# A change to a kernel

A Trainium2 kernel in Tile. Each change is traced through the code before it is run; then its result is given, and at the end why.

## The inputs

From the reference program:

~~~python
kernel_name = 'mk_gnn_preln_d4_gnn_r16_a962d7'
~~~

The reference program's inputs, by name, type and shape:

~~~text
x: float32 [6250, 128]
src: int32 [100000]
dst: int32 [100000]
edge_attr_3: float32 [100000, 3]
L0_gnn_W1: float32 [128, 128]
L0_gnn_b1: float32 [128]
L0_gnn_W2: float32 [128, 128]
L0_gnn_b2: float32 [128]
L2_gnn_W: float32 [128, 128]
L2_gnn_b: float32 [128]
L3_gnn_W1: float32 [131, 128]
L3_gnn_b1: float32 [128]
L3_gnn_W2: float32 [128, 128]
L3_gnn_b2: float32 [128]
L3_gnn_gamma: float32 [128]
L3_gnn_beta: float32 [128]
~~~

## The kernel

This version passes the check below. Parts that the changes do not touch are left out, as marked.

~~~python
from contextlib import ExitStack
import concourse.bass as bass
import concourse.tile as tile
from concourse import mybir
from concourse.masks import make_identity
F32 = mybir.dt.float32
F16 = mybir.dt.float16
I32 = mybir.dt.int32
AF = mybir.ActivationFunctionType
ALU = mybir.AluOpType
AX = mybir.AxisListType
PSUM = bass.MemoryType.PSUM
# ... lines 13 to 16 left out
NC = 49
NP = NC * P
NT = 784
NTR = 782
GT = 16
NG = NT // GT
# ... lines 23 to 27 left out
LAG = 3
# ... lines 29 to 39 left out
SB = 240
# ... lines 41 to 49 left out
AH = 7
ZG = 2 * LAG + 3
EXTRA = 0
PUMP = 1
class Gnn:
# ... lines 55 to 330 left out
        yield
        y = nd.tile([P, P], F32, name="y")
        nc.vector.scalar_tensor_tensor(y, pn, self.rd_dn[:, c:c + 1], self.b2, op0=ALU.mult, op1=ALU.add)
        nc.vector.scalar_tensor_tensor(x, y, 0.0, x, op0=ALU.max, op1=ALU.add)
        self.store_x(3, c, x)
        h = nd.tile([P, P], F32, name="hh")
        yield from self.ln_relu(h, x)
        nc.scalar.dma_start(self.h3[c * P:(c + 1) * P, :], h)
        yield
        pt = self.pn()
        nc.tensor.transpose(pt, h, self.ident)
        yield
        hT = nd.tile([P, P], F32, name="s")
        nc.scalar.copy(hT, pt)
        yield
        pg = self.pn()
        nc.tensor.matmul(pg, hT, self.w31a, start=True, stop=True)
        yield
        gt = nd.tile([P, P], F32, name="v")
        if self.split:
            nc.vector.scalar_tensor_tensor(gt, pg, self.up3, self.b31u, op0=ALU.mult, op1=ALU.add)
            yield
            z = self.zg[:, c, :, :]
            nc.scalar.copy(z[:, 0, :], gt)
            yield
            nc.vector.tensor_sub(z[:, 1, :], gt, z[:, 0, :])
        else:
            nc.vector.tensor_add(gt, pg, self.b31)
        self.store(4, c, gt)
    def fin_mlp(self, c, aT):
        nc, nd = self.nc, self.nd
        x = self.load_x(3, c)
        pn = self.pn()
        nc.tensor.matmul(pn, aT, self.w32, start=True, stop=True)
        s = nd.tile([P, P], F32, name="s")
        h = nd.tile([P, P], F32, name="hh")
        nc.sync.dma_start(h, self.h3[c * P:(c + 1) * P, :])
        nc.vector.tensor_add(s, pn, h)
        y = nd.tile([P, P], F32, name="y")
        nc.vector.scalar_tensor_tensor(y, self.b32, self.deg[:, c:c + 1], s, op0=ALU.mult, op1=ALU.add)
        z = nd.tile([P, P], F32, name="z")
        self.whole(self.layernorm(z, y))
        nc.vector.tensor_mul(z, z, self.gam)
        nc.vector.tensor_add(z, z, self.bet)
        o = nd.tile([P, P], F32, name="o")
        nc.vector.tensor_add(o, z, x)
        nc.scalar.dma_start(self.io["out"][c * P:(c + 1) * P, :], o)
    def fast(self):
        nc, tc, dr = self.nc, self.tc, self.dr
        self.tabs = {k: dr.tile([NP, 2 * P], F16, name=f"tabs{k}") for k in (0, 1, 3)}
        self.amat = [dr.tile([P, NC * SB], F16, name=f"amat{b}") for b in range(XA // SB)]
        with tc.tile_pool(name="node", bufs=NDB) as self.nd, tc.tile_pool(name="zparts", bufs=1) as zp, ExitStack() as ctx:
            xa = zp.tile([P, NC, P], F32, name="xa")
            za = zp.tile([P, NC, 2 * P], F16, name="za")
            zb = [xa[:, c, :].bitcast(F16).rearrange("p (a b) -> p a b", a=2) for c in range(NC)]
            for k, a in enumerate(range(0, NC, 7)):
                (nc.sync if k % 2 else nc.scalar).dma_start(
                    xa[:, a:a + 7, :], self.io["x"][a * P:(a + 7) * P, :].rearrange("(c p) d -> p c d", p=P))
            with tc.tile_pool(name="deg", bufs=1) as dp:
                self.count(dp)
                self.fast_degrees(dp)
                run = self.window_edges(dp)
                mv = self.first_moments(dp, xa)
                self.prep0(dp, mv, xa, za)
                self.window_columns(zp, dp, run)
            za = [za[:, c, :].rearrange("p (a b) -> p a b", a=2) for c in range(NC)]
            self.sum_pools(ctx)
            self.ab, self.blocks = ctx.enter_context(tc.tile_pool(name="amat", bufs=1)).tile([P, 2, NC, SB], F16, name="a"), [None, None]
            self.zp, self.zput = za, zb
            self.windows_and_sum()
            self.route_prep()
            self.mlp_prep()
            self.zp = zb
            self.fast_sum(1, DENSE[1], self.fin_gcn2)
        self.zput = None
        ctx0 = self.ctx.enter_context(ExitStack())
        if True:
            zp = ctx0.enter_context(tc.tile_pool(name="zrows", bufs=1))
            self.zt = zp.tile([P, ZG * GT * P], F32, name="zt")
            k = NC * SB
# ... lines 411 to 417 stand in the diff
                self.sum_pools(ctx)
                for a in range(0, NC, 7):
                    self.nc.sync.dma_start(za[:, a:a + 7, :], self.tabs[3][a * P:(a + 7) * P, :].rearrange("(c p) d -> p c d", p=P))
                self.zp = [za[:, c, :].rearrange("p (a b) -> p a b", a=2) for c in range(NC)]
                self.fast_sum(3, DENSE[2], self.fin_mean)
        self.nd = ctx0.enter_context(tc.tile_pool(name="node", bufs=NDB))
        self.fast_mlp()
        ctx0.close()
    def count(self, tmp):
        nc = self.nc
        HW, B = 14, 112
        lo = tmp.tile([P, NT], I32, name="lo")
        nc.vector.tensor_single_scalar(lo, self.dstT, 15, op=ALU.bitwise_and)
        hi = tmp.tile([P, NT], I32, name="hi")
        nc.vector.tensor_single_scalar(hi, self.dstT, 4, op=ALU.logical_shift_right)
        lof, hif = tmp.tile([P, NT], F16, name="lof"), tmp.tile([P, NT], F16, name="hif")
        nc.vector.tensor_copy(lof, lo)
        hb = tmp.tile([P, NT], I32, name="hb")
        nc.gpsimd.iota(hb, pattern=[[8, NG], [0, GT]], base=-3, channel_multiplier=0)
        nc.vector.tensor_sub(hif, hi, hb)
        num = tmp.tile([P, 16, B], F16, name="num")
        nc.vector.tensor_copy(num, self.iota16[:, :16].unsqueeze(2).to_broadcast([P, 16, B]))
        zero = tmp.tile([P, 512], F16, name="zero")
        nc.gpsimd.memset(zero, 0.0)
        with self.tc.tile_pool(name="psd", bufs=1, space=PSUM) as psd:
            pd = psd.tile([P, 512], F32, name="pd")
            nc.tensor.matmul(pd[:16, :], zero[:, :16], zero, start=True, stop=False, skip_group_check=True)
            for t0 in range(0, NT, B):
                ol = tmp.tile([P, 16, B], F16, name="ol", bufs=3)
                nc.vector.tensor_tensor(ol, lof[:, t0:t0 + B].unsqueeze(1).to_broadcast([P, 16, B]), num, op=ALU.is_equal)
                oh = tmp.tile([P, HW, B], F16, name="ohh", bufs=3)
                nc.vector.tensor_tensor(oh, hif[:, t0:t0 + B].unsqueeze(1).to_broadcast([P, HW, B]), num[:, :HW, :],
                                        op=ALU.is_equal)
                for j in range(B):
                    g = (t0 + j) // GT
                    nc.tensor.matmul(pd[:16, 8 * g:8 * g + HW], ol[:, :, j], oh[:, :, j], start=False,
                                     stop=(t0 + j == NT - 1), skip_group_check=True)
            self.cnt = tmp.tile([16, 8 * NC], F32, name="cnt")
            nc.vector.tensor_copy(self.cnt, pd[:16, 3:3 + 8 * NC])
    def fast_degrees(self, dp):
        nc = self.nc
        sel = dp.tile([16, 240], F32, name="sel")
        nc.gpsimd.memset(sel, 0.0)
        nc.gpsimd.affine_select(out=sel, in_=sel, pattern=[[-1, 240]], compare_op=ALU.not_equal,
                                fill=1.0, base=112, channel_multiplier=1)
        d3 = self.cnt.rearrange("l (c j) -> l c j", j=8)
        pn = self.pn()
        for j in range(8):
            nc.tensor.matmul(pn[:, :NC], sel[:, 112 - 16 * j:240 - 16 * j], d3[:, :, j],
                             start=(j == 0), stop=(j == 7))
        nc.vector.tensor_copy(self.deg, pn[:, :NC])
        self.degrees()
        QW = NW // ST
        pt = self.pn()
        nc.tensor.transpose(pt[:NC, :], self.deg, self.ident)
        dT = dp.tile([NC, P], F32, name="dT")
        nc.vector.tensor_copy(dT, pt[:NC, :])
        dd = self.dr.tile([NC, P], F32, name="degd")
        nc.sync.dma_start(dd, dT)
        dw = dp.tile([ST, QW, WN], F32, name="dw")
        nc.sync.dma_start(dw.rearrange("p k d -> p (k d)"),
                          dd.rearrange("a b -> (a b)")[0:N].rearrange("(p k) -> p k", p=ST))
        cw = dp.tile([ST, QW], F32, name="cw")
        nc.vector.tensor_reduce(cw, dw, axis=AX.X, op=ALU.add)
        cs = dp.tile([ST, QW + 1], F32, name="cs")
        nc.vector.memset(cs[:, 0:1], 0.0)
        for k in range(QW):
            nc.vector.tensor_add(cs[:, k + 1:k + 2], cs[:, k:k + 1], cw[:, k:k + 1])
        before = dp.tile([ST, ST], F32, name="bef")
        nc.gpsimd.memset(before, 1.0)
        nc.gpsimd.affine_select(out=before, in_=before, pattern=[[1, ST]], compare_op=ALU.is_gt,
                                fill=0.0, base=0, channel_multiplier=-1)
        pb = self.pn()
        nc.tensor.matmul(pb[:ST, 0:1], before, cs[:, QW:QW + 1], start=True, stop=True)
        of = dp.tile([ST, QW], F32, name="of")
        nc.vector.tensor_scalar(of, cs[:, :QW], pb[:ST, 0:1], None, op0=ALU.add)
        self.woff = self.cp.tile([ST, QW], I32, name="woff")
        nc.vector.tensor_copy(self.woff, of)
    def window_edges(self, wt):
        QW = NW // ST
# ... lines 498 to 531 left out
    def windows_and_sum(self):
        with self.tc.tile_pool(name="psw", bufs=2, space=PSUM) as self.psw, \
                self.tc.tile_pool(name="woh", bufs=3) as self.wop:
# ... lines 535 to 571 left out
    def load_counts(self, b, i, end=None):
        for h in [end] if end else range(AH, NC + 1, AH):
            self.nc.sync.dma_start(self.ab[:, i, h - AH:h, :].rearrange("p h d -> p (h d)"), self.amat[b][:, (h - AH) * SB:h * SB])
    def sum_pools(self, ctx):
        tc = self.tc
        def pool(name, bufs, **kw):
            return ctx.enter_context(tc.tile_pool(name=name, bufs=bufs, **kw))
# ... lines 579 to 581 left out
    def fast_sum(self, k, X, fin, make=False):
        nc, tc, acc = self.nc, self.tc, self.acc
        ab, rp, op, psa = self.ab, self.rows_p, self.oh_p, self.psa
        with ExitStack() as ctx2:
            ctx2.enter_context(tc.manual_schedule(engines={mybir.EngineType.Pool}))
            state, done, full, live = {"rest": X}, set(), set(), []
            def advance():
                for c in range(NC):
                    s, e = c * P, (c + 1) * P
                    if c not in done and all(b in full for b in range(s // SB, -(-min(e, X) // SB))) and (e <= X or e <= state["rest"]):
                        live.append(fin(c, acc[:, s:e]))
                        done.add(c)
            def pump():
                for f in list(live):
# ... lines 596 to 604 left out
            def dense(b, k2, later):
# ... lines 606 to 609 left out
                for h in range(NC):
# ... lines 611 to 613 left out
                    if later is not None and h % AH == AH - 1:
                        self.load_counts(later, k2, h + 1)
# ... lines 616 to 625 left out
            def gathered():
                upto = X
                for g in range(max(0, (X - 177) // P), NG):
# ... lines 629 to 649 left out
                    state["rest"] = NP if g == NG - 1 else P * g + 80
                    advance()
            it = gathered()
            blocks = self.blocks
            order = [b for b in blocks if b is not None and b * SB < X]
            order += [b for b in range(X // SB) if b not in blocks]
# ... lines 656 to 660 left out
            first = blocks.index(order[0]) if order[0] in blocks else 0
            slot = [(first + n) % 2 for n in range(len(order))]
            def place(n):
                b, i = order[n], slot[n]
                there = blocks[i] == b
                blocks[i] = b
# ... lines 667 to 672 left out
            else:
                for n in range(2):
                    if not place(n):
                        self.load_counts(order[n], slot[n])
# ... lines 677 to 702 left out
    def mlp_prep(self):
# ... lines 704 to 710 left out
        def parts(pool, v, shape, put):
# ... lines 712 to 717 left out
        with self.tc.tile_pool(name="parts", bufs=3) as pool:
            w = pool.tile([3, P], F32, name="wf")
            nc.vector.tensor_scalar(w, self.w31b, self.up3[:3, :], None, op0=ALU.mult)
            parts(pool, w, [3, P], lambda i, h: nc.sync.dma_start(w3[i], h))
            Q = NT // 4
            for a in range(0, NT, Q):
# ... lines 724 to 727 left out
                parts(pool, v, [P, 3, Q], lambda i, h: nc.sync.dma_start(row(self.at3[i]), h))
# ... lines 729 to 731 left out
    def fast_mlp(self):
        nc, tc = self.nc, self.tc
        BF, I16 = mybir.dt.bfloat16, mybir.dt.int16
        with ExitStack() as ctx:
            def pool(name, bufs, **kw):
                return ctx.enter_context(tc.tile_pool(name=name, bufs=bufs, **kw))
# ... lines 738 to 795 left out
            def close(G):
# ... lines 797 to 806 left out
                for c in [g - 1] * (g > 0) + [g] * (g == NG - 1):
# ... lines 808 to 817 left out
            for g in range(NG):
                nxt = load(g + 1) if g + 1 < NG else None
# ... lines 820 to 866 left out
    def route_prep(self):
# ... lines 868 to 884 left out
        with self.tc.tile_pool(name="flat", bufs=1) as fp:
# ... lines 886 to 904 left out
    def fast_route(self):
# ... lines 906 to 908 left out
        with ExitStack() as ctx:
# ... lines 910 to 922 left out
            zs, ohs, slots, made = {}, {}, {}, set()
            def load():
                for t in range(NT):
                    g, j = divmod(t, GT)
                    if j == 0:
                        k = (g - NG) % ZG * GT * P
                        zs[g] = self.zt[:, k:k + GT * P].rearrange("p (j d) -> p j d", j=GT)
                    self.gather(zs[g][:, j, :], self.tab[2], t)
# ... lines 931 to 941 left out
            def rows(g):
# ... lines 943 to 950 left out
                if g + 1 < NG:
# ... lines 952 to 954 left out
                if made[k] is None:
                    made[k] = self.slot_rows(zp, g, k)
            class Item:
                def __init__(self, s, g):
                    self.s, self.g = s, g
            def own_load(it):
                if it.g + 2 < NC:
                    it.xc = rp.tile([P, P], F32, name="xc", bufs=4)
                    nc.sync.dma_start(it.xc, self.xt[it.g + 2])
            def u_load(it):
                it.uw = rp.tile([P, GT // 4, 2, P], F16, name="uw")
                for q in range(GT // 4):
                    r0 = P * it.g + 32 * q
                    nc.sync.dma_start(it.uw[:, q, :, :].rearrange("p a b -> p (a b)"), uts[it.s][r0:r0 + P, :])
                it.pe, it.ms = {}, {}
                own_load(it)
            def u_rows(it, q):
                pe = it.pe[q] = pse.tile([P, 4, P], F32, name="pe")
                for i in range(4):
                    j = q * 4 + i
                    for k in range(2):
                        nc.tensor.matmul(pe[:, i, :], ohs[it.g][:, j * P:(j + 1) * P], it.uw[:, q, k, :],
                                         start=(k == 0), stop=(k == 1))
            def product(it, q):
                if q == 0:
                    it.pr = rp.tile([P, DC, PT * CAPS], F32, name="pr")
                if q * 4 < PT:
                    n = 4 * CAPS
                    o = it.pr[:, :, q * n:q * n + n].rearrange("p d n -> p n d")
                else:
                    if q * 4 == PT:
                        it.pd = rp.tile([P, (GT - PT) * CAPS, DC], F32, name="pd")
                    o = it.pd[:, (q * 4 - PT) * CAPS:(q * 4 - PT + 4) * CAPS, :]
                nc.vector.tensor_mul(o, zs[it.g][:, q * 4:q * 4 + 4, :].rearrange("p j (c d) -> p (j c) d", d=DC),
                                     it.pe[q].rearrange("p j (c d) -> p (j c) d", d=DC))
            def logits_pe(it, h):
                if h == 0:
                    it.lp = self.pn()[:, :PT * CAPS]
                for d in range(DC // 2 * h, DC // 2 * (h + 1)):
                    nc.tensor.matmul(it.lp, self.ident, it.pr[:, d, :], start=(d == 0), stop=(d == DC - 1))
            def exponentials(it):
                it.ex = rp.tile([P, GT, CAPS], F32, name="ex")
                ex = it.ex.rearrange("p j c -> p (j c)")
                nc.scalar.activation(ex[:, :PT * CAPS], it.lp, AF.Exp, scale=1.0 / USC)
            def logits_rest(it):
                it.lg = rp.tile([P, (GT - PT) * CAPS], F32, name="lg")
                nc.vector.tensor_reduce(it.lg, it.pd, axis=AX.X, op=ALU.add)
            def exponentials_rest(it):
                ex = it.ex.rearrange("p j c -> p (j c)")
                nc.scalar.activation(ex[:, PT * CAPS:], it.lg, AF.Exp, scale=1.0 / USC)
            def softmax_a(it):
                it.sm = rp.tile([P, GT], F32, name="sm")
                nc.vector.tensor_reduce(it.sm, it.ex, axis=AX.X, op=ALU.add)
            def softmax_b(it):
                nc.vector.reciprocal(it.sm, it.sm)
            def softmax_c(it):
                it.pw = rp.tile([P, GT, CAPS], F32, name="pw")
                nc.vector.tensor_mul(it.pw, it.ex, it.sm.unsqueeze(2).to_broadcast([P, GT, CAPS]))
            def messages(it, q, on_pool):
                at = it.g + it.s * LAG
                pool = POOLT[0 if at < 2 * LAG else 1 if at < NG else 2][q]
                z, pw, k = zs[it.g], it.pw, q * 8
                if q not in it.ms:
                    it.ms[q] = rp.tile([P, 8, P], F32, name="ms")
                e, a, b = (nc.gpsimd, 8 - pool, 8) if on_pool else (nc.vector, 0, 8 - pool)
                if a < b:
                    e.tensor_mul(it.ms[q][:, a:b, :].rearrange("p j (c d) -> p (j c) d", d=DC),
                                 z[:, k + a:k + b, :].rearrange("p j (c d) -> p (j c) d", d=DC),
                                 pw[:, k + a:k + b, :].rearrange("p j c -> p (j c)").unsqueeze(2)
                                 .to_broadcast([P, (b - a) * CAPS, DC]))
            def scatter(it, q):
                if q == 0:
                    it.pl = psl.tile([P, GT // 4, P], F32, name="pl")
                for i in range(8):
                    self.to_slots(it.pl, q * 8 + i, it.ms[q][:, i, :], slots[it.g][0])
            def slots_out(it):
                it.sl = rp.tile([P, GT // 4, P], F32, name="sl", bufs=1)
                nc.scalar.copy(it.sl, it.pl)
            def collect(it, h):
                g, ring = it.g, rings[it.s]
# ... lines 1035 to 1043 stand in the diff
                pass
            def fin_a(it, c):
                f = Fin()
                f.s, f.c = it.s, c
                if f.s == 2:
                    f.x = rp.tile([P, P], F32, name="x", bufs=3)
                    nc.sync.dma_start(f.x, self.xd[1][c * P:(c + 1) * P, :])
                r = rings[it.s][:, c % 3 * P:c % 3 * P + P]
                a, sq = rp.tile([P, P], F32, name="ac"), rp.tile([P, P], F32, name="aq", bufs=1)
                nc.scalar.copy(a, r)
                nc.scalar.activation(sq, r, AF.Square)
                if c + 3 < NC:
                    nc.scalar.copy(r, it.xc)
                f.a, f.sq = a, sq
                return f
            def fin_t(f, pn):
                f.pn = pn
                nc.tensor.transpose(f.pn[:, :P], f.a, self.ident)
                nc.tensor.matmul(f.pn[:, P:P + CAPS], f.sq, self.capsel, start=True, stop=True)
            def fin_b(f):
                sc = USC if f.s < 2 else 1.0
                f.nr = rp.tile([P, CAPS], F32, name="nr")
                nc.scalar.activation(f.nr, f.pn[:, P:P + CAPS], AF.Sqrt, scale=1.0 / sc ** 2)
            def fin_c(f):
                sc = USC if f.s < 2 else 1.0
                f.rn = rp.tile([P, CAPS], F32, name="rn")
                nc.vector.tensor_scalar(f.rn, f.nr, 1e-12 / sc, None, op0=ALU.max)
            def fin_c2(f):
                nc.vector.reciprocal(f.rn, f.rn)
            def fin_c3(f):
                f.u = rp.tile([P, P], F32, name="us")
                nc.vector.tensor_mul(f.u.rearrange("p (c d) -> p c d", d=DC), f.pn[:, :P].rearrange("p (c d) -> p c d", d=DC),
                                     f.rn.unsqueeze(2).to_broadcast([P, CAPS, DC]))
                if f.s < 2:
                    f.b = rp.tile([P, 2, P], F16, name="ub")
                    nc.scalar.copy(f.b[:, 0, :], f.u)
            def fin_d(f):
                c = f.c
                if f.s < 2:
                    nc.vector.tensor_sub(f.b[:, 1, :], f.u, f.b[:, 0, :])
                    nc.sync.dma_start(uts[f.s + 1][PAD + c * P:PAD + (c + 1) * P, :], f.b.rearrange("p a b -> p (a b)"))
                    made.add((f.s, c))
                else:
                    nc.vector.tensor_add(f.x, f.x, f.u)
                    nc.sync.dma_start(self.xd[2][c * P:(c + 1) * P, :], f.x)
                    st = rp.tile([P, 6], F32, name="st")
                    nc.vector.bn_stats(st, f.x)
                    f.mv = rp.tile([P, 2], F32, name="mv", bufs=4)
                    nc.vector.bn_aggr(f.mv, st)
            def fin_e(f):
                f.sd = rp.tile([P, 1], F32, name="sd")
                nc.scalar.activation(f.sd, f.mv[:, 1:2], AF.Sqrt, bias=self.epst, scale=TSC ** -2)
            def fin_f(f):
                f.rs = rp.tile([P, 1], F32, name="rs")
                nc.vector.reciprocal(f.rs, f.sd)
            def fin_f2(f):
                rs, b = f.rs, rp.tile([P, 1], F32, name="lb")
                nc.vector.scalar_tensor_tensor(b, f.mv[:, 0:1], -1.0, rs, op0=ALU.mult, op1=ALU.mult)
                f.h, f.z = rp.tile([P, P], F32, name="hr"), rp.tile([P, 2, P], F16, name="ub")
                for o in (f.h, f.z[:, 0, :]):
                    nc.scalar.activation(o, f.x, AF.Relu, scale=rs, bias=b)
            def fin_g(f):
                nc.vector.tensor_sub(f.z[:, 1, :], f.h, f.z[:, 0, :])
                nc.sync.dma_start(self.tabs[3][f.c * P:(f.c + 1) * P, :], f.z.rearrange("p a b -> p (a b)"))
            def ready(it):
                return it.s == 0 or (it.s - 1, min(it.g + 1, NC - 1)) in made
            items = [Item(s, step - s * LAG) for step in range(NG) for s in range(3) if step >= s * LAG]
            items += [Item(s, g) for s in (1, 2) for g in range(NG - s * LAG, NG)]
            order = {"P": eng.Pool, "V": eng.DVE, "A": eng.Activation, "T": eng.PE, "S": eng.SP}
            ctx.enter_context(tc.manual_schedule(engines={order[e] for e in ORDER}))
            rows_load(0)
            made_rows = rows(0)
            for _ in made_rows:
                pass
            slot_rows(0, 0)
            slot_rows(0, 1)
            u_load(items[0])
# ... lines 1121 to 1126 stand in the diff
                    upto = GT * (I.g + I.s * LAG + 1) + GT * (I.s + 2) / 3
                nxt = items[n + 1] if n + 1 < len(items) else None
                early = nxt and ready(nxt)
                if I and I.s == 0 and I.g + 1 < NG:
                    made_rows = rows(I.g + 1)
                fins = []
                for op in SLOT.split():
                    o, k = op[0], int(op[1:] or 0)
                    if o == "C" and K:
                        collect(K, k)
                    elif o == "l" and early:
                        u_load(nxt)
                    elif o == "p" and I:
                        product(I, k)
                    elif o == "u" and I:
                        u_rows(I, k)
                    elif o == "v" and nxt:
                        if nxt.s == 0:
                            for _ in made_rows:
                                pass
                        if early:
                            u_rows(nxt, k)
                    elif o == "a" and K:
                        fins = [fin_a(K, c) for c in chunks(K)]
                    elif o == "t" and fins:
                        pn = self.pn(4)
                        for i, f in enumerate(fins):
                            fin_t(f, pn[:, 2 * P * i:])
                    elif o == "b":
                        for f in fins:
                            fin_b(f)
                    elif o == "e":
                        for f in L:
                            fin_e(f)
                    elif o == "s" and J:
                        (softmax_a, softmax_b, softmax_c)[k](J)
                    elif o in "mM" and J:
                        messages(J, k, o == "M")
                    elif o == "S" and J:
                        scatter(J, k)
                    elif o == "R" and I:
                        logits_pe(I, k)
                    elif o == "x" and I:
                        exponentials(I)
                    elif o == "r" and I:
                        logits_rest(I)
                    elif o == "X" and I:
                        exponentials_rest(I)
                    elif o == "c":
                        for f in fins:
                            (fin_c, fin_c2, fin_c3)[k](f)
                    elif o == "d":
                        for f in fins:
                            fin_d(f)
                    elif o == "f":
                        for f in L:
                            (fin_f, fin_f2)[k](f)
                    elif o == "g":
                        for f in L:
                            fin_g(f)
                    elif o == "o" and J:
                        slots_out(J)
                    elif o == "w":
                        next(made_rows, None)
                    elif o == "W" and nxt and nxt.s == 0:
                        slot_rows(nxt.g, k)
                    elif o == "G":
                        feed(upto - k)
                if nxt and not early:
                    if ready(nxt):
                        u_load(nxt)
                        u_rows(nxt, 0)
                        u_rows(nxt, 1)
                    else:
                        nxt = None
                if nxt or n + 1 >= len(items):
                    n += 1
                    if nxt and nxt.s == 0:
# ... lines 1205 to 1210 stand in the diff
        with tc.tile_pool(name="sl", bufs=2) as sp, tc.tile_pool(name="sl1", bufs=1) as s1, \
                tc.tile_pool(name="sps", bufs=2, space=PSUM) as ps:
            agg = self.dr.tile([NP + P, P], F32, name="agg")
            utab = self.dr.tile([NP, P], F32, name="utab")
            zero = s1.tile([P, P], F32, name="szero")
            nc.vector.memset(zero, 0.0)
            ti = s1.tile([P, 1], I32, name="sti")
            nc.gpsimd.iota(ti, pattern=[[1, 1]], base=TRASH, channel_multiplier=1)
            trash = s1.tile([P, 1], F32, name="strash")
            nc.vector.tensor_copy(trash, ti)
            low = s1.tile([ST, ST], F32, name="slow")
            nc.gpsimd.memset(low, 1.0)
            nc.gpsimd.affine_select(out=low, in_=low, pattern=[[-1, ST]], compare_op=ALU.is_gt,
                                    fill=0.0, base=0, channel_multiplier=1)
            def edges(make):
                nc.sync.dma_start(agg.rearrange("(k p) d -> p k d", p=P),
                                  zero.unsqueeze(1).to_broadcast([P, NC + 1, P]))
                with tc.For_i(0, E // ST, 1) as t:
                    si = sp.tile([ST, 1], I32, name="si")
                    nc.sync.dma_start(si, self.io["srcE"][bass.ds(t * ST, ST), :])
                    di = sp.tile([ST, 1], I32, name="di")
                    nc.sync.dma_start(di, self.io["dstE"][bass.ds(t * ST, ST), :])
                    dr_ = sp.tile([ST, ST], I32, name="drw")
                    nc.scalar.dma_start(dr_, self.io["dstE"][bass.ds(t * ST, ST), :].rearrange("a b -> b a").to_broadcast([ST, ST]))
                    df = sp.tile([ST, 1], F32, name="df")
                    nc.vector.tensor_copy(df, di)
                    drf = sp.tile([ST, ST], F32, name="drf")
                    nc.vector.tensor_copy(drf, dr_)
                    x = make(t, si, di)
                    same = sp.tile([ST, ST], F32, name="same")
                    nc.vector.tensor_scalar(same, drf, df, None, op0=ALU.is_equal)
                    pm = ps.tile([P, P], F32, name="pm")
                    nc.tensor.matmul(pm[:ST, :], same, x, start=True, stop=True)
                    xs = sp.tile([ST, P], F32, name="xs")
                    nc.vector.tensor_copy(xs, pm[:ST, :])
                    before = sp.tile([ST, ST], F32, name="before")
                    nc.vector.tensor_mul(before, same, low)
                    cnt = sp.tile([ST, 1], F32, name="cnt")
                    nc.vector.tensor_reduce(cnt, before, axis=AX.X, op=ALU.add)
                    nc.vector.tensor_scalar(cnt, cnt, 0.5, None, op0=ALU.is_lt)
                    ix = sp.tile([ST, 1], F32, name="ixf")
                    nc.vector.tensor_sub(ix, df, trash[:ST])
                    nc.vector.tensor_mul(ix, ix, cnt)
                    nc.vector.tensor_add(ix, ix, trash[:ST])
                    ii = sp.tile([ST, 1], I32, name="ixi")
                    nc.vector.tensor_copy(ii, ix)
                    nc.gpsimd.indirect_dma_start(out=agg, out_offset=bass.IndirectOffsetOnAxis(ap=ii[:, 0:1], axis=0),
                                                 in_=xs, in_offset=None, compute_op=ALU.add)
            def rows(table, ix, name):
                r = sp.tile([ST, P], F32, name=name)
                nc.gpsimd.indirect_dma_start(out=r, out_offset=None, in_=table,
                                             in_offset=bass.IndirectOffsetOnAxis(ap=ix[:, 0:1], axis=0))
                return r
            def chunk(c, own=None):
                a = sp.tile([P, P], F32, name="sa")
                nc.sync.dma_start(a, agg[c * P:(c + 1) * P, :])
                pt = ps.tile([P, P], F32, name="pm")
                nc.tensor.matmul(pt, a, self.ident, start=True, stop=own is None)
                if own is not None:
                    nc.tensor.matmul(pt, own, self.ident, start=False, stop=True)
                aT = sp.tile([P, P], F32, name="saT")
                nc.vector.tensor_copy(aT, pt)
                return aT
            self.h = [s1.tile([P, P], F32, name=f"sh{c}") for c in range(NC)]
            self.first_h()
            edges(lambda t, si, di: self.ones[:ST, :])
            for c in range(NC):
                a = sp.tile([P, P], F32, name="sa")
                nc.sync.dma_start(a, agg[c * P:(c + 1) * P, :])
                nc.vector.tensor_copy(self.deg[:, c:c + 1], a[:, 0:1])
            self.degrees()
            for c in range(NC):
                self.prep0_slow(c)
            for k, fin in ((0, self.fin_gcn1), (1, self.fin_gcn2)):
                edges(lambda t, si, di: rows(self.tab[k], si, "sr"))
                for c in range(NC):
                    own = sp.tile([P, P], F32, name="sown")
                    nc.sync.dma_start(own, self.tab[k][c * P:(c + 1) * P, :])
                    self.whole(fin(c, chunk(c, own)))
            for c in range(NC):
# ... lines 1291 to 1338 left out
    def build(self):
# ... lines 1340 to 1343 left out
        with tc.tile_pool(name="tmp", bufs=1) as self.tmp:
# ... lines 1345 to 1349 left out
        with br.Else():
            self.split = False
            with tc.tile_pool(name="node", bufs=2) as self.nd:
# ... lines 1353 to 1398 left out
~~~

## The check

Each version is built for the chip and then run in the instruction-level simulator with its race detector on. The run must end, and the outputs must be finite and agree with the reference within bounds. A version can fail by a data race, a semaphore race, a deadlock, NaN or inf, wrong values, a read of memory that it has not written, or a refusal by the build. The simulator fills memory that was never written with NaN and refuses most reads of bytes that still belong to an earlier tile. Tile gives a tile its slot at its first write; tiles of one tag take their slots in the order in which the code first writes them, while other ready work may be reordered; a deadlock over slots is found when the kernel is built.

## Change 1, to the kernel above

~~~diff
--- before.py
+++ after.py
@@ -411,7 +411,7 @@
             self.ab = self.zt[:, :k].bitcast(F16).rearrange("p (i h d) -> p i h d", i=2, h=NC)
             za = self.zt[:, k:k + NC * P].bitcast(F16).rearrange("p (c d) -> p c d", c=NC)
             self.fast_route()
-            self.blocks = [0, 1]
+            self.blocks = [0, None]
             self.zg = ctx0.enter_context(tc.tile_pool(name="zg", bufs=1)).tile([P, NC, 2, P], F16, name="zg")
             with ExitStack() as ctx:
                 self.nd = ctx.enter_context(tc.tile_pool(name="node", bufs=NDB))
@@ -1035,9 +1035,7 @@
                 self.from_slots(ring, g, it.sl, slots[g][1], h)
                 if it.s == 2 and h:
                     del zs[g], ohs[g], slots[g]
-                    for i in range(2):
-                        if g == NG - ZG + 3 * i + 2:
-                            self.load_counts(i, i)
+                    done[0] = g
             def chunks(it):
                 return [it.g - 1] * (it.g > 0) + [it.g] * (it.g == NG - 1)
             class Fin:
@@ -1121,6 +1119,7 @@
             u_rows(items[0], 0)
             u_rows(items[0], 1)
             feed(GT)
+            done, parts = [0], list(range(AH, NC + 1, AH))
             I, J, K, L, n, upto = items[0], None, None, [], 0, GT
             while I or J or K or L:
                 if I:
@@ -1205,6 +1204,8 @@
                         slot_rows(nxt.g, 0)
                         slot_rows(nxt.g, 1)
                 L = [f for f in fins if f.s == 2]
+                if K and parts and done[0] >= NG - ZG + 2:
+                    self.load_counts(0, 0, parts.pop(0))
                 I, J, K = nxt, I, J
     def slow(self):
         nc, tc = self.nc, self.tc
~~~

### Trace

1. Hunks in order.
 - `self.blocks = [0, 1]` becomes `[0, None]`: the list that `fast_sum` reads to decide which count blocks are already in `self.ab`.
 - `collect`: the calls `self.load_counts(i, i)` at two groups go; `done[0] = g` takes their place under `if it.s == 2 and h:`.
 - Before the loop: `done, parts = [0], list(range(AH, NC + 1, AH))`.
 - Loop end: `self.load_counts(0, 0, parts.pop(0))` when `K and parts and done[0] >= NG - ZG + 2`. It writes part of `ab[:, 0]`, which aliases `zt`.

2. Memory map of `zt`: 9·16·128 = 18432 fp32 words. `k = NC * SB` = 11760, so `ab` is 23520 fp16: block slot 0 holds words 0–5879, slot 1 holds 5880–11759. `za` takes 11760–18031. Rows of group g lie at `(g - NG) % ZG * GT * P`: group 40 at 0, 41 at 2048, 42 at 4096–6143, 43 at 6144, 45 at 10240–12287, 48 at 16384. Slot 0 thus overlies groups 40, 41 and 42, and slot 1 overlies 42 to 45. The threshold is 49 − 9 + 2 = 42, the last group under slot 0.

3. Are all readers of groups 40–42 behind the first part load? The list holds (0,48), (1,45), (2,42) for step 48, so (2,42) is the last item on group 42. Its `product` runs as `I`, its `messages` on Vector and Pool as `J`, and `collect` as `K`, an iteration later. `done[0] = g` comes with `del zs[g]`, after all reads in program order. The load at the end of that iteration is later still. `ab` is a bitcast view of the same tile `zt`, so the framework's access history orders the DMA write after those reads. No access is left unordered.

4. Could a gather refill words 0–5879 later? Groups 43–48 go to words 6144 and up, and no group follows 48. Group 42's gather precedes its products. That closes.

5. Do seven parts get issued? `list(range(7, 50, 7))` is 7, 14, 21, 28, 35, 42, 49: seven ends. Items after (2,42): (1,46), (1,47), (1,48), then (2,43) to (2,48), nine. With (2,42) itself, ten items stand as `K` once `done[0]` is 42.
 - First trip: K = (2,42), end 7, rows 0–6, fp16 0–1679.
 - Fourth: K = (1,48), end 28; the condition still holds, since `done[0]` keeps 42.
 - Seventh: K = (2,45), end 49, rows 42–48, up to fp16 11759.
 Three items remain with `parts` empty. A bubble with `nxt = None` makes K empty for a trip but does not advance `n`, so it loses no item. The loop cannot end before K has drained.

6. Does `load_counts` accept the third argument? `for h in [end] if end else range(AH, NC + 1, AH)` iterates over one end, and writes `self.ab[:, 0, h - 7:h, :]` from `self.amat[0][:, (h - 7) * 240:h * 240]`: 1680 fp16 on each side, 128 partitions, an ordinary HWDGE copy between DRAM and SBUF. Legal. `self.ab` is set before `self.fast_route()`.

7. Names: `done` is a closure cell of `fast_route`, assigned before the loop, where the printed calls to `collect` stand. The `parts` function belongs to `mlp_prep`. Whether left-out lines of `fast_route` use either name is not visible.

8. Who now fills slot 1? In `fast_sum(3, DENSE[2], ...)`, `blocks` is `[0, None]`: the first list gives `[0]`, the second appends 1, 2, and so on, since 1 is not in `blocks`. `first` is 0, `slot` is 0, 1, 0, 1. `place(0)` sees `blocks[0] == 0`; `place(1)` compares None with 1, so `there` is false and `self.load_counts(order[1], slot[1])` loads all seven pieces of block 1. Its return line is left out, but the printed `if not place(n)` fits it. `order[1]` needs X of at least 480; DENSE is not printed, and `XA // SB` suggests whole blocks.

9. Is that later load ordered? It writes words 5880–11759, last read through groups 42–45 by messages in `fast_route`; same tile, tracked. `za` begins at 11760, so its loads are disjoint. Matmuls on block 1 follow in program order and wait for these DMAs. The Trainium skill warns that a shared queue does not order DMAs; here completion waits generated per dependency do it.

10. Deadlock: a part load on SP waits only for Vector and Pool reads traced earlier, and no new tile or slot appears. Nothing circular.

11. Weighing: the riskiest access is the first part load over group 40's rows, closed by `done[0] = g` in (2,42)'s final collect. The seven-of-ten count covers block 0, and `place(1)` covers block 1. The forecast is a pass, with the unseen DENSE value as the residue.

Verdict before the run: it passes the check (chance of passing: 88 in 100).

### Result

The version passed the check.

## Why change 1 passed

A near version produced NaN or inf:

~~~text
NonfiniteError: zt_15042 has 232 nan elements, 0.7552083333333334%
~~~

From that version to this one:

~~~diff
--- before.py
+++ after.py
@@ -1036,4 +1036,5 @@
                 if it.s == 2 and h:
                     del zs[g], ohs[g], slots[g]
+                    done[0] = g
             def chunks(it):
                 return [it.g - 1] * (it.g > 0) + [it.g] * (it.g == NG - 1)
@@ -1119,5 +1120,5 @@
             u_rows(items[0], 1)
             feed(GT)
-            early_rows = list(range(AH, NC + 1, AH))
+            done, parts = [0], list(range(AH, NC + 1, AH))
             I, J, K, L, n, upto = items[0], None, None, [], 0, GT
             while I or J or K or L:
@@ -1204,6 +1205,6 @@
                         slot_rows(nxt.g, 1)
                 L = [f for f in fins if f.s == 2]
-                if K and early_rows and NG - ZG + 2 not in zs:
-                    self.load_counts(0, 0, early_rows.pop(0))
+                if K and parts and done[0] >= NG - ZG + 2:
+                    self.load_counts(0, 0, parts.pop(0))
                 I, J, K = nxt, I, J
     def slow(self):
~~~

The weakest place is the start of the part loads: words 0 to 5879 of `zt` serve both slot 0 and the ring rows of groups 4 to 6, 13 to 15 and so on up to 40 to 42. `done[0] >= NG - ZG + 2` means 42. `done` starts at 0 and is set only under `it.s == 2 and h`, so it reaches 42 only after group 42's last product and messages have been traced. Ten items, (2,42) included, then pass as `K`, enough for seven parts.

The near version tested `NG - ZG + 2 not in zs`. That is also true before `load` has created `zs[42]`, so its seven parts are spent from the first trips with a `K`. Later gathers refill those words with fp32 rows, while `self.blocks = [0, None]` still claims that block 0 is there. The message fits: 232 NaN at 0.7552 % is of 30720 elements, which is 128 × 240, one `[P, SB]` piece of `ab`. Likely the dense sum read fp32 bits as fp16; its lines are left out, and the message names no reader. The deciding rule comes from the code: block 0 must be loaded after the last use of the rows it overlies. Tile's dependencies order the accesses as traced but cannot choose that place.

On a chip. No chip run of this version is shown, and a pass in the simulator leaves that open.

The trace in hindsight. Steps 3 and 5 decided it: `done[0] = g` follows the last use of group 42, and seven parts fit into ten trips. The recounts hold: groups 40 to 42 under slot 0, seven ends, nine items after (2,42), `za` up to word 18031. Step 10's "waits only for Vector and Pool reads traced earlier" is false: the load also overwrites what the gathers of groups 40 to 42 wrote, so it depends on those writes too; still no cycle. Step 7 left the use of the names in unseen lines open, and step 8 rested on the unprinted return of `place` and on DENSE; the pass shows that neither breaks this version. Steps 3 and 4 never set the threshold against a test that is true before group 42 exists, which is the near version's fault.

To carry over. When a prefetch is moved into memory still used as a ring, check that its condition is false before the last occupant arrives as well as while it is live, and that enough trips remain for every part; absence from a dictionary does not tell finished from not yet started.
